# A change to a kernel

A Trainium2 kernel in raw Bass. Each change is traced through the code before it is run; then its result is given, and at the end why.

## The inputs

From the reference program:

~~~python
kernel_name = 'mk_dlrm_tower_d1_rec_r8_db43e5'
~~~

The reference program's inputs, by name, type and shape:

~~~text
r_dense_x: float32 [512, 128]
ids: int32 [512, 26]
tbl_0: float32 [1000, 128]
tbl_1: float32 [1250, 128]
tbl_2: float32 [1250, 128]
tbl_3: float32 [12500, 128]
tbl_4: float32 [1000, 128]
tbl_5: float32 [1250, 128]
tbl_6: float32 [12500, 128]
tbl_7: float32 [1000, 128]
tbl_8: float32 [125000, 128]
tbl_9: float32 [1250, 128]
tbl_10: float32 [1250, 128]
tbl_11: float32 [1000, 128]
tbl_12: float32 [1000, 128]
tbl_13: float32 [1000, 128]
tbl_14: float32 [1250, 128]
tbl_15: float32 [1000, 128]
tbl_16: float32 [12500, 128]
tbl_17: float32 [1000, 128]
tbl_18: float32 [12500, 128]
tbl_19: float32 [12500, 128]
tbl_20: float32 [1250, 128]
tbl_21: float32 [1250, 128]
tbl_22: float32 [12500, 128]
tbl_23: float32 [1000, 128]
tbl_24: float32 [1250, 128]
tbl_25: float32 [12500, 128]
W_top1: float32 [479, 512]
b_top1: float32 [512]
W_top2: float32 [512, 256]
b_top2: float32 [256]
W_top3: float32 [256, 1]
~~~

## The kernel

This version passes the check below. Parts that the changes do not touch are left out, as marked.

~~~python
from contextlib import ExitStack
import numpy as np
import concourse.bass as bass
from concourse import mybir
P = 128
B = 512
D = 128
N_FIELDS = 26
N_SLOTS = 27
N1, N2 = 512, 256
TILES = B // P
Q = 4
G = P // Q
PAD = 32
ONEHOT = [0, 4, 7, 11, 12, 13, 15, 17, 23, 1]
FIELD_ROWS = [1000] * 9 + [1250]
CHUNKS = [-(-n // P) for n in FIELD_ROWS]
MAX_CHUNKS = max(CHUNKS)
GATHERED = [f for f in range(N_FIELDS) if f not in ONEHOT]
# ... lines 20 to 33 stand in the diff
WEIGHTS = 6 * 16
REST = 4
NJ = N_SLOTS - 1
SET_G = 8
HALF = Q // 2
SETS = G // SET_G
GRAM_BANKS = 3
RECTS = [(1, 2)] + [(j, 3) for j in range(3, N_SLOTS, 3)]
NC = 3
# ... lines 43 to 52 stand in the diff
assert N_PACKED <= NC * P
ACT_RECTS_EARLY = [8, 7, 6]
ACT_RECTS_LATE = [5, 4]
LAST_CHUNKS = (2, 1, 0)
assert rect_at(7) <= 2 * P and rect_at(5) <= P and rect_at(6) >= P
EARLY_J = RECTS[6][0] - 1
ALU = mybir.AluOpType
ACT = mybir.ActivationFunctionType
F32 = mybir.dt.float32
F16 = mybir.dt.float16
F32R = mybir.dt.float32r
BF16 = mybir.dt.bfloat16
I32 = mybir.dt.int32
def tower(nc, dense, ids, ids_by_field, tables, w1_pairs, w1_dense, b1, w2, b2, w3, out):
    with ExitStack() as ctx:
        def sb(name, shape, dt=F32):
            return ctx.enter_context(nc.sbuf_tensor(name, shape, dt))
        def psum(name, shape):
            return ctx.enter_context(nc.psum_tensor(name, shape, F32))
        def sem(name):
            return ctx.enter_context(nc.semaphore(name))
        ids_sb = sb("ids_sb", [P, TILES, N_FIELDS], I32)
        dense_sb = sb("dense_sb", [P, TILES, D])
        rows = sb("rows", [P, TILES, NG, D])
        xt = sb("xt", [P, TILES, P, PAD])
        dense_t = sb("dense_t", [P, TILES, P])
        gram_sb = sb("gram_sb", [P, NJ, G])
        pairs = sb("pairs", [P, NJ, PAD])
        packed = sb("packed", [P, NC * P])
        pairs_t = sb("pairs_t", [P, NC, P])
        h1 = sb("h1", [P, N1 // P, P])
        h2 = sb("h2", [P, N2 // P, P])
        y_sb = sb("y_sb", [P, TILES])
        w1p_sb = sb("w1p_sb", [P, NC, N1])
        w1d_sb = sb("w1d_sb", [P, N1])
        w2_sb = sb("w2_sb", [P, N1 // P, N2])
        w3_sb = sb("w3_sb", [P, N2 // P])
        b1_sb = sb("b1_sb", [P, N1 // P])
        b2_sb = sb("b2_sb", [P, N2 // P])
        ident = sb("ident", [P, P])
        zeros = sb("zeros", [P, B], BF16)
        row_of = sb("row_of", [P, MAX_CHUNKS], I32)
        field_of = sb("field_of", [P, NO], I32)
        row_f = sb("row_f", [P, MAX_CHUNKS])
# ... lines 97 to 103 stand in the diff
        low = sb("low", [P, 2, MAX_CHUNKS, D], F32R)
        tr_ps = [psum(f"tr_ps{i}", [P, 4, P]) for i in range(2)]
        gram_ps = [psum(f"gram_ps{i}", [P, 512]) for i in range(GRAM_BANKS)]
        act_ps = psum("act_ps", [P, 512])
        dve_ps = psum("dve_ps", [P, 512])
        top_ps = psum("top_ps", [P, 4, P])
        pick_ps = gram_ps[1:]
        ids_ps_dve = [dve_ps, gram_ps[0]]
        ids_ps_act = [act_ps[:], top_ps[:].rearrange("p c n -> p (c n)")]
        h1_ps = [act_ps[:, 0:P], act_ps[:, P:2 * P], dve_ps[:, 0:P], dve_ps[:, P:2 * P]]
        h1_ps_last = [act_ps[:, 0:P], tr_ps[1][:, 0, :], dve_ps[:, 0:P], tr_ps[0][:, 0, :]]
        back_ps_last = [gram_ps[2][:, 0:P], gram_ps[1][:, 0:P], gram_ps[0][:, 0:P]]
        h2_ps = [top_ps[:, 0, :], top_ps[:, 1, :]]
        h2_ps_last = [act_ps[:, 0:P], dve_ps[:, 0:P]]
        y_ps = top_ps[:, 2, 0:1]
        ids_in = sem("ids_in")
        dense_in = sem("dense_in")
# ... lines 121 to 127 stand in the diff
        row_ready = sem("row_ready")
# ... lines 129 to 137 stand in the diff
        onehot_dve = sem("onehot_dve")
        onehot_act = sem("onehot_act")
        low_ready = sem("low_ready")
        pick_done = sem("pick_done")
        pick_out = sem("pick_out")
        dense_ready = sem("dense_ready")
        dense_out = sem("dense_out")
        tr_ready = sem("tr_ready")
        tr_out_dve = sem("tr_out_dve")
        tr_out_act = sem("tr_out_act")
        gram_ready = sem("gram_ready")
        gram_out_dve = sem("gram_out_dve")
        gram_out_act = sem("gram_out_act")
        pairs_ready = sem("pairs_ready")
        packed_dve = sem("packed_dve")
        packed_act = sem("packed_act")
# ... lines 154 to 156 left out
        back_ready = sem("back_ready")
        back_out_dve = sem("back_out_dve")
        back_out_act = sem("back_out_act")
        h1_ready = sem("h1_ready")
        h1_out_dve = sem("h1_out_dve")
        h1_out_act = sem("h1_out_act")
        h2_ready = sem("h2_ready")
        h2_out_dve = sem("h2_out_dve")
        h2_out_act = sem("h2_out_act")
        y_ready = sem("y_ready")
        y_out = sem("y_out")
        stored = sem("stored")
# ... lines 169 to 183 stand in the diff
            ni = j0 + nj - 1
            to = packed[:, rect_at(r):rect_at(r) + nj * ni].rearrange("p (j i) -> p j i", j=nj)
            return to, pairs[:, j0 - 1:j0 - 1 + nj, 0:ni]
        @block.sync
        def _(sp):
            sp.dma_start(ids_sb[:], ids.rearrange("(p t) f -> p t f", t=TILES)).then_inc(ids_in, 16)
            for o, f in enumerate(ONEHOT):
                if o >= TABLES:
                    sp.wait_ge(low_ready, REST * (o - TABLES + 1))
                sp.dma_start(table[:, o % TABLES, 0:CHUNKS[o]], tables[f].rearrange("(p c) d -> p c d", c=CHUNKS[o])
                             ).then_inc(table_in[o % TABLES], 16)
                if o == TABLES - 1:
                    sp.dma_start(dense_sb[:], dense.rearrange("(p t) d -> p t d", t=TILES)).then_inc(dense_in, 16)
                if o == WEIGHTS_AFTER:
                    sp.dma_start(w1p_sb[:], w1_pairs).then_inc(weights_in, 16)
                    sp.dma_start(w1d_sb[:], w1_dense).then_inc(weights_in, 16)
                    sp.dma_start(w2_sb[:], w2.rearrange("(c k) n -> k c n", k=P)).then_inc(weights_in, 16)
                    sp.dma_start(w3_sb[:], w3).then_inc(weights_in, 16)
                    sp.dma_start(b1_sb[:], b1).then_inc(weights_in, 16)
                    sp.dma_start(b2_sb[:], b2).then_inc(weights_in, 16)
            sp.wait_ge(y_out, TILES)
            sp.dma_start(out.rearrange("(p t) o -> p (t o)", t=TILES), y_sb[:]).then_inc(stored, 16)
            sp.wait_ge(stored, 16)
        @block.gpsimd
        def _(pool):
            pool.memset(ident[:], 0.0).then_inc(ident_zero, 1)
            pool.iota(field_of[:], pattern=[[1, NO]], base=0, channel_multiplier=0).then_inc(row_ready, 1)
            pool.iota(row_of[:], pattern=[[P, MAX_CHUNKS]], base=0, channel_multiplier=1).then_inc(row_ready, 1)
# ... lines 212 to 221 stand in the diff
                                                ).then_inc(gathered[t][n], 16)
        @block.scalar
        def _(act):
            act.dma_start(field_ids[:], ids_by_field).then_inc(field_ids_in, 16)
            def picked(o):
                act.wait_ge(pick_done, o + 1)
                act.activation(xt[:, :, :, NG + 1 + o], pick_ps[o % 2][:].rearrange("d (t p) -> d t p", t=TILES),
                               ACT.Copy).then_inc(pick_out, 1)
# ... lines 230 to 243 stand in the diff
                act.activation(pairs_t[:, 0:NC - 1, :].rearrange("k c p -> k (c p)"), gram_ps[0][:, 0:(NC - 1) * P],
                               ACT.Copy).then_inc(back_out_act, 1)
            def back_last(c, n):
                act.wait_ge(last_back_ready, n)
                act.activation(pairs_t[:, c, :], back_ps_last[c], ACT.Copy).then_inc(last_back_out[c], 1)
            def first_layer(n):
                act.wait_ge(h1_ready, n * (N1 // P))
                for m in (0, 1):
                    act.activation(h1[:, m, :], h1_ps[m], ACT.Relu, bias=b1_sb[:, m:m + 1]).then_inc(h1_out_act, 1)
            def second_layer(n):
                act.wait_ge(h2_ready, n)
                for m in (0, 1):
                    last = act.activation(h2[:, m, :], h2_ps[m], ACT.Relu, bias=b2_sb[:, m:m + 1])
# ... lines 257 to 263 stand in the diff
                    act.activation(*rect(r), ACT.Copy)
                act.wait_ge(pairs_ready, 2 * n + 1)
# ... lines 266 to 296 stand in the diff
                act.wait_ge(distance_ready, o + 1)
# ... lines 298 to 307 stand in the diff
                if o == 2:
                    act.wait_ge(dense_ready, 1)
# ... lines 310 to 324 stand in the diff
                if r == 7:
                    last.then_inc(last_packed_act, 1)
            back_last(2, 1)
            act.wait_ge(pairs_ready, 2 * TILES + 1)
            for r in ACT_RECTS_LATE:
                act.activation(*rect(r), ACT.Copy).then_inc(last_packed_act, 1)
            back_last(0, 3)
            second_layer(TILES - 1)
            for k, m in enumerate((0, 1)):
                act.wait_ge(h1_ready, (TILES - 1) * (N1 // P) + 2 * k + 1)
                act.activation(h1[:, m, :], h1_ps_last[m], ACT.Relu, bias=b1_sb[:, m:m + 1]).then_inc(h1_out_act, 1)
            third_layer(TILES - 1)
            act.wait_ge(h2_ready, TILES)
            act.activation(h2[:, 0, :], h2_ps_last[0], ACT.Relu, bias=b2_sb[:, 0:1]).then_inc(h2_out_act, 1)
            third_layer(TILES)
        @block.vector
        def _(dve):
            dve.memset(zeros[:], 0.0).then_inc(zeros_ready, 1)
# ... lines 343 to 392 stand in the diff
            def pack(n):
                dve.wait_ge(pairs_ready, 2 * n + 1)
                for r in range(len(RECTS)):
                    if r not in ACT_RECTS_EARLY + ACT_RECTS_LATE:
                        last = dve.tensor_copy(*rect(r))
                last.then_inc(packed_dve, 1)
            def back(n):
                dve.wait_ge(back_ready, n)
                dve.tensor_copy(pairs_t[:, NC - 1, :], gram_ps[1][:, 0:P]).then_inc(back_out_dve, 1)
            def first_layer(n):
                dve.wait_ge(h1_ready, n * (N1 // P))
# ... lines 404 to 430 stand in the diff
            dve.tensor_copy(pairs_t[:, 1, :], back_ps_last[1]).then_inc(last_back_out[1], 1)
            for k, m in enumerate((2, 3)):
                dve.wait_ge(h1_ready, (TILES - 1) * (N1 // P) + 2 * k + 2)
                dve.tensor_scalar(h1[:, m, :], h1_ps_last[m], b1_sb[:, m:m + 1], 0.0, ALU.add, ALU.max
                                  ).then_inc(h1_out_dve, 1)
            dve.wait_ge(h2_ready, TILES + 1)
            dve.tensor_scalar(h2[:, 1, :], h2_ps_last[1], b2_sb[:, 1:2], 0.0, ALU.add, ALU.max
# ... lines 438 to 496 stand in the diff
            def dense_part(t, parts=range(N1 // P)):
                if t:
                    pe.wait_ge(h1_out_act, 2 * t)
                    pe.wait_ge(h1_out_dve, 2 * t)
                ps = h1_banks(t)
                for m in parts:
# ... lines 503 to 508 stand in the diff
                    last = pe.transpose(gram_ps[0][:, c * P:(c + 1) * P] if c < NC - 1 else gram_ps[1][:, 0:P],
                                        packed[:, c * P:(c + 1) * P], ident[:])
                last.then_inc(back_ready, 1)
            def back_last(c):
                if c == 2:
                    pe.wait_ge(last_packed_act, 1)
                elif c == 1:
                    pe.wait_ge(last_packed_act, 2)
                else:
                    pe.wait_ge(last_packed_act, 3)
                    pe.wait_ge(packed_dve, TILES)
                pe.transpose(back_ps_last[c], packed[:, c * P:(c + 1) * P], ident[:]).then_inc(last_back_ready, 1)
            def first_layer_last(c, last):
                pe.wait_ge(last_back_out[c], 1)
                for m in (0, 2, 1, 3):
                    made = pe.matmul(h1_ps_last[m], w1p_sb[:, c, m * P:(m + 1) * P], pairs_t[:, c, :],
                                     start=False, stop=last, skip_group_check=True)
                    if last:
                        made.then_inc(h1_ready, 1)
            def h1_banks(t):
                return h1_ps_last if t == TILES - 1 else h1_ps
            def first_layer(t, parts):
                pe.wait_ge(back_out_act, t + 1)
                pe.wait_ge(back_out_dve, t + 1)
                for m in parts:
                    for c in range(NC):
# ... lines 535 to 550 stand in the diff
                for c, m in ((0, 0), (0, 1), (2, 0), (2, 1), (1, 0), (3, 0), (1, 1), (3, 1)):
                    if c % 2 and m == 0:
                        pe.wait_ge((h1_out_act, h1_out_dve)[c // 2], 2 * t + 2)
                    last = pe.matmul(h2_ps_last[m], w2_sb[:, c, m * P:(m + 1) * P], h1[:, c, :],
                                     start=(c == 0), stop=(c == 3))
                    if c == 3:
                        last.then_inc(h2_ready, 1)
            def third_layer(t):
                pe.wait_ge(h2_out_act, t + 1)
                if t:
                    pe.wait_ge(y_out, t)
                for c in range(N2 // P):
                    if t == TILES - 1 and c == 1:
                        pe.wait_ge(h2_out_dve, 1)
                    last = pe.matmul(y_ps, h2[:, c, :], w3_sb[:, c:c + 1], start=(c == 0),
                                     stop=(c == N2 // P - 1))
                last.then_inc(y_ready, 1)
# ... lines 568 to 635 stand in the diff
def kernel(**inputs):
    import concourse.bacc as bacc
    from concourse.bass_utils import run_bass_kernel_spmd as run
    a = {k: np.ascontiguousarray(v) for k, v in inputs.items()}
    w1 = a["W_top1"]
    n_pairs = N_SLOTS * (N_SLOTS - 1) // 2
    w1_pairs = np.zeros((P, NC, N1), w1.dtype)
    for r, (j0, nj) in enumerate(RECTS):
        for j in range(j0, j0 + nj):
            for i in range(j):
                c, k = divmod(rect_at(r) + (j - j0) * (j0 + nj - 1) + i, P)
                w1_pairs[k, c] = w1[pair_row(i, j)]
    laid = {
        "dense": a["r_dense_x"],
        "ids": a["ids"],
        "ids_by_field": np.ascontiguousarray(
            a["ids"].reshape(Q, G, TILES, N_FIELDS).transpose(3, 2, 1, 0).reshape(N_FIELDS, B)[ONEHOT]),
        "w1_pairs": w1_pairs,
        "w1_dense": np.ascontiguousarray(w1[n_pairs:]),
        "b1": np.ascontiguousarray(a["b_top1"].reshape(N1 // P, P).T),
        "w2": a["W_top2"],
        "b2": np.ascontiguousarray(a["b_top2"].reshape(N2 // P, P).T),
        "w3": np.ascontiguousarray(a["W_top3"].reshape(N2 // P, P).T),
    }
    for f in range(N_FIELDS):
        laid[f"table{f}"] = a[f"tbl_{f}"]
    for o, f in enumerate(ONEHOT):
        rows = np.zeros((CHUNKS[o] * P, D), a[f"tbl_{f}"].dtype)
        rows[0:len(a[f"tbl_{f}"])] = a[f"tbl_{f}"]
        laid[f"table{f}"] = np.ascontiguousarray(rows.reshape(CHUNKS[o], P, D).transpose(1, 0, 2)).reshape(CHUNKS[o] * P, D)
    nc = bacc.Bacc("TRN2", target_bir_lowering=False, num_devices=1)
    ap = {k: nc.dram_tensor(k, v.shape, mybir.dt.from_np(v.dtype), kind="ExternalInput").ap() for k, v in laid.items()}
    out = nc.dram_tensor("y", (B, 1), F32, kind="ExternalOutput").ap()
    tower(nc, ap["dense"], ap["ids"], ap["ids_by_field"], [ap[f"table{f}"] for f in range(N_FIELDS)],
          ap["w1_pairs"], ap["w1_dense"], ap["b1"], ap["w2"], ap["b2"], ap["w3"], out)
    return run(nc, [laid], core_ids=[0]).results[0]["y"]
~~~

## The check

Each version is built for the chip and then run in the instruction-level simulator with its race detector on. The run must end, and the outputs must be finite and agree with the reference within bounds. A version can fail by a data race, a semaphore race, a deadlock, NaN or inf, wrong values, a read of memory that it has not written, or a refusal by the build. The simulator fills memory that was never written with NaN and refuses most reads of bytes that still belong to an earlier tile. The race detector takes semaphore waits and drains, with what follows from them, as order. Queue order serves between TensorE's matmuls and transposes, except in the row-tile case below; on another engine it does not order a compute instruction's write after an earlier compute instruction's read, whatever the distance. It also counts as data races, when nothing orders them, two engines on one PSUM bank and 32-partition quadrant, reads included; two matmuls from different row tiles of one tiling mode into one bank and quadrant; and two Pool instructions in which different Q7 cores both read or both write the same 16 partitions, the cores being counted from each operand's start partition. A wait on an engine's compute instruction covers its earlier compute instructions. Most reads of SBUF or PSUM bytes last written under another tensor's name are refused, padding included.

## Change 1, to the kernel above

~~~diff
--- before.py
+++ after.py
@@ -20,14 +20,15 @@
 NG = len(GATHERED)
 NO = len(ONEHOT)
 SLOT_FIELD = [N_FIELDS] + GATHERED + ONEHOT
-FULL_BANKS = (NG - 1) // 4
-BANK_SLOTS = [range(4 * n + 1, 4 * n + 5) for n in range(FULL_BANKS)]
-BANK_SLOTS += [slots for slots in (range(4 * FULL_BANKS + 1, NG), range(NG, NG + 1)) if slots]
-NT = len(BANK_SLOTS)
-TR_OUT = [(NT + 1) // 2, NT // 2]
-DVE_CHUNKS = {8: ((0, 1), (2, 3, 4)), 10: ((0, 1, 2), (3, 4, 5))}
-SHARED_COLS = {8: 192, 10: 368}
-DVE_PARTS = 3
+BANKS = [range(n, n + 4) for n in range(1, NG + 1, 4)]
+LAST_BANKS = BANKS[:-1] + [range(NG - 3, NG), range(NG, NG + 1)]
+BANK_SLOTS = [BANKS] * (TILES - 1) + [LAST_BANKS]
+TR_BEFORE = [sum(len(banks) for banks in BANK_SLOTS[:t]) for t in range(TILES + 1)]
+TR_OUT = [[sum((len(banks) + 1 - p) // 2 for banks in BANK_SLOTS[:t]) for t in range(TILES + 1)] for p in (0, 1)]
+DVE_CHUNKS = [6 if o % 2 == 0 else 5 for o in range(NO - 1)] + [7]
+DVE_BEFORE = [sum(DVE_CHUNKS[:o]) for o in range(NO + 1)]
+SPREAD_AT = (0, 32)
+SPREAD_ROWS = SPREAD_AT[1] + NO
 WARM_UP = (4, 10)
 WEIGHTS_AFTER = 3
 TABLES = 2
@@ -43,10 +44,6 @@
 def rest_pieces(o):
     at = [CHUNKS[o] * r // REST for r in range(REST + 1)]
     return [slice(at[r], at[r + 1]) for r in range(REST)]
-def shared(o):
-    return DVE_CHUNKS[CHUNKS[o]][-1][-1] + 1
-def act_cols(o):
-    return (CHUNKS[o] - shared(o)) * B - SHARED_COLS[CHUNKS[o]]
 def rect_at(r):
     return sum(nj * (j0 + nj - 1) for j0, nj in RECTS[:r])
 N_PACKED = rect_at(len(RECTS))
@@ -97,7 +94,8 @@
         row_neg = sb("row_neg", [P, MAX_CHUNKS])
         field_ids = sb("field_ids", [NO, B], I32)
         field_ids16 = sb("field_ids16", [P, B], F16)
-        select = sb("select", [P, NO, P], F16)
+        first = sb("first", [P, P], F16)
+        select = sb("select", [SPREAD_ROWS, NO, P], F16)
         onehot = sb("onehot", [P, 2, MAX_CHUNKS, B], F32R)
         table = sb("table", [P, TABLES, MAX_CHUNKS, D])
         high = sb("high", [P, 2, MAX_CHUNKS, D], F32R)
@@ -121,7 +119,7 @@
         weights_in = sem("weights_in")
         field_ids_in = sem("field_ids_in")
         table_in = [sem(f"table_in{i}") for i in range(TABLES)]
-        gathered = [[sem(f"gathered{t}_{n}") for n in range(NT)] for t in range(TILES)]
+        gathered = [[sem(f"gathered{t}_{n}") for n in range(len(BANK_SLOTS[t]))] for t in range(TILES)]
         zeros_ready = sem("zeros_ready")
         ident_zero = sem("ident_zero")
         ident_ready = sem("ident_ready")
@@ -129,9 +127,11 @@
         pad_zero = sem("pad_zero")
         row_f_ready = sem("row_f_ready")
         row_neg_ready = sem("row_neg_ready")
+        first_ready = sem("first_ready")
         select_ready = sem("select_ready")
         ids16_zero = sem("ids16_zero")
         ids16_ready = sem("ids16_ready")
+        ids16_again = sem("ids16_again")
         ids_spread = sem("ids_spread")
         distance_ready = sem("distance_ready")
         high_ready = sem("high_ready")
@@ -169,15 +169,15 @@
         block = ctx.enter_context(nc.Block())
         def gram_block(s, q):
             return gram_sb[PAD * q:PAD * q + NJ, :, s * SET_G:(s + 1) * SET_G]
-        def gram_block_ps(s, q):
-            v = gram_ps[s % GRAM_BANKS][PAD * q:PAD * q + NJ, 0:SET_G * HALF * NJ]
+        def gram_block_ps(t, s, q):
+            v = gram_ps[(t * SETS + s) % GRAM_BANKS][PAD * q:PAD * q + NJ, 0:SET_G * HALF * NJ]
             v = v.rearrange("i (g n) -> i g n", g=SET_G)
             r = q % HALF
             return v[:, :, r * NJ:(r + 1) * NJ].rearrange("i g j -> i j g")
         def group_order(bank, w):
             return bank[:, 0:w, :].rearrange("d s (q g) -> d g q s", q=Q)
         def tile_slots(t, n):
-            slots = BANK_SLOTS[n]
+            slots = BANK_SLOTS[t][n]
             return xt[:, t, :, slots[0]:slots[-1] + 1].rearrange("d (g q) s -> d g q s", q=Q)
         def rect(r):
             j0, nj = RECTS[r]
@@ -212,10 +212,12 @@
             pool.wait_ge(ident_zero, 1)
             pool.affine_select(out=ident[:], in_=ident[:], compare_op=ALU.not_equal, fill=1.0, base=0,
                                pattern=[[-1, P]], channel_multiplier=1).then_inc(ident_ready, 1)
+            for t in (2, 3):
+                pool.memset(xt[:, t, :, N_SLOTS:PAD], 0.0).then_inc(pad_zero, 1)
             pool.wait_ge(ids_in, 16)
             for t in range(TILES):
-                for n in range(NT):
-                    for s in BANK_SLOTS[n]:
+                for n in range(len(BANK_SLOTS[t])):
+                    for s in BANK_SLOTS[t][n]:
                         f = SLOT_FIELD[s]
                         pool.indirect_dma_start(rows[:, t, s - 1, :], None, tables[f],
                                                 bass.IndirectOffsetOnAxis(ids_sb[:, t, f:f + 1], 0)
@@ -230,14 +232,14 @@
             def transposed(t, banks):
                 for n in banks:
                     if n % 2 == 1:
-                        act.wait_ge(tr_ready, t * NT + (n + 1))
-                        act.activation(tile_slots(t, n), group_order(tr_ps[1], len(BANK_SLOTS[n])), ACT.Copy
+                        act.wait_ge(tr_ready, TR_BEFORE[t] + n + 1)
+                        act.activation(tile_slots(t, n), group_order(tr_ps[1], len(BANK_SLOTS[t][n])), ACT.Copy
                                        ).then_inc(tr_out_act, 1)
             def gram(t, sets=range(SETS)):
                 for s in sets:
                     act.wait_ge(gram_ready, t * SETS + (s + 1))
                     for q in (0, 1):
-                        last = act.activation(gram_block(s, q), gram_block_ps(s, q), ACT.Copy)
+                        last = act.activation(gram_block(s, q), gram_block_ps(t, s, q), ACT.Copy)
                     last.then_inc(gram_out_act, 1)
             def back(n):
                 act.wait_ge(back_ready, n)
@@ -257,7 +259,7 @@
                 last.then_inc(h2_out_act, 1)
             def third_layer(n):
                 act.wait_ge(y_ready, n)
-                act.activation(y_sb[:, bass.ds(n - 1, 1)], y_ps, ACT.Copy).then_inc(y_out, 1)
+                act.activation(y_sb[:, n - 1:n], y_ps, ACT.Copy).then_inc(y_out, 1)
             def pack(n):
                 act.wait_ge(pairs_ready, 2 * n)
                 for r in ACT_RECTS_EARLY:
@@ -266,31 +268,13 @@
                 for r in ACT_RECTS_LATE:
                     last = act.activation(*rect(r), ACT.Copy)
                 last.then_inc(packed_act, 1)
-            def step(t, third):
-                if third:
-                    transposed(t, (0, 1))
-                pack(t)
-                if third:
-                    second_layer(t - 1)
-                back(t)
-                transposed(t, (2, 3))
-                if third:
-                    third_layer(t - 1)
-                transposed(t, range(4, NT))
-                first_layer(t)
-                gram(t)
-            def act_part(o, c):
-                cols = SHARED_COLS[CHUNKS[o]]
-                return (0, cols) if c == shared(o) else ((c - shared(o)) * B - cols, 0)
             def onehots(o):
-                part = onehot[:, o % 2].rearrange("k c b -> k (c b)")[:, CHUNKS[o] * B - act_cols(o):CHUNKS[o] * B]
+                part = onehot[:, o % 2, DVE_CHUNKS[o]:CHUNKS[o]]
                 act.wait_ge(ids_spread, o + 1)
                 if o >= 2:
                     act.wait_ge(pick_done, o - 1)
-                for c in range(shared(o), CHUNKS[o]):
-                    at, cols = act_part(o, c)
-                    last = act.activation(part[:, at:at + B - cols], ids_ps_act[o % 2][:, cols:], ACT.Abs,
-                                          bias=row_neg[:, c:c + 1])
+                for c in range(DVE_CHUNKS[o], CHUNKS[o]):
+                    last = act.activation(onehot[:, o % 2, c], ids_ps_act[o % 2], ACT.Abs, bias=row_neg[:, c:c + 1])
                 last.then_inc(distance_ready, 1)
                 act.wait_ge(table_in[o % TABLES], 16 * (o // TABLES + 1))
                 act.activation(high[:, o % 2, 0:CHUNKS[o]], table[:, o % TABLES, 0:CHUNKS[o]], ACT.Copy).then_inc(high_ready, 1)
@@ -298,10 +282,14 @@
                 act.activation(part, part.bitcast(F32), ACT.Relu, scale=-1.0, bias=1.0).then_inc(onehot_act, 1)
             act.wait_ge(row_f_ready, 1)
             act.activation(row_neg[:], row_f[:], ACT.Copy, scale=-1.0).then_inc(row_neg_ready, 1)
+            act.wait_ge(field_ids_in, 16)
+            act.wait_ge(ids16_zero, 1)
+            act.activation(field_ids16[SPREAD_AT[1]:SPREAD_ROWS], field_ids[:], ACT.Copy).then_inc(ids16_again, 1)
+            act.activation(xt[:, 1, :, N_SLOTS:PAD], zeros[:, 0:1].rearrange("d (p s) -> d p s", p=1
+                                                                           ).to_broadcast([P, P, PAD - N_SLOTS]), ACT.Copy
+                           ).then_inc(pad_zero, 1)
             act.wait_ge(row_neg_ready, 1)
             for o in range(NO):
-                if o == NO - 1:
-                    transposed(0, (0, 1))
                 onehots(o)
                 if o >= 1:
                     picked(o - 1)
@@ -310,15 +298,36 @@
                     act.activation(xt[:, :, :, 0].rearrange("d t (g q) -> d t g q", q=Q),
                                    tr_ps[0][:, :, :].rearrange("d t (q g) -> d t g q", q=Q), ACT.Copy)
                     act.activation(dense_t[:], tr_ps[0][:, :, :], ACT.Copy).then_inc(dense_out, 1)
-            transposed(0, range(2, NT))
+                if o == NO - 2:
+                    transposed(0, (1,))
+                if o == NO - 1:
+                    transposed(0, (3,))
+            transposed(1, (1,))
             picked(NO - 1)
-            transposed(1, (0, 1))
+            transposed(1, (3,))
             act.wait_ge(pairs_ready, 1)
             gram(0)
+            pack(1)
+            gram(1)
+            back(1)
+            transposed(2, (1,))
             act.wait_ge(weights_in, WEIGHTS)
-            step(1, False)
-            with act.Fori(2, TILES) as t:
-                step(t, True)
+            pack(2)
+            first_layer(1)
+            second_layer(1)
+            back(2)
+            transposed(2, (3,))
+            third_layer(1)
+            first_layer(2)
+            gram(2)
+            pack(3)
+            transposed(3, (1,))
+            second_layer(2)
+            back(3)
+            third_layer(2)
+            transposed(3, (3,))
+            first_layer(3)
+            gram(3)
             act.wait_ge(pairs_ready, 2 * TILES)
             for r in ACT_RECTS_EARLY:
                 last = act.activation(*rect(r), ACT.Copy)
@@ -343,50 +352,61 @@
             dve.wait_ge(row_ready, 2)
             dve.tensor_copy(row_f[:], row_of[:]).then_inc(row_f_ready, 1)
             dve.wait_ge(row_f_ready, 1)
-            dve.tensor_scalar(select[:], field_of[:].rearrange("k (o p) -> k o p", p=1
-                                                               ).to_broadcast([P, NO, P]),
-                              row_f[:, 0:1], None, ALU.is_equal).then_inc(select_ready, 1)
+            dve.tensor_scalar(first[:], field_of[:, 0:1].to_broadcast([P, P]), row_f[:, 0:1], None, ALU.is_equal
+                              ).then_inc(first_ready, 1)
             dve.memset(field_ids16[:], 0.0).then_inc(ids16_zero, 1)
+            dve.memset(xt[:, 0, :, N_SLOTS:PAD], 0.0).then_inc(pad_zero, 1)
             dve.wait_ge(field_ids_in, 16)
             dve.wait_ge(ids16_zero, 1)
             dve.tensor_copy(field_ids16[0:NO], field_ids[:]).then_inc(ids16_ready, 1)
+            for at, n in zip(SPREAD_AT, (SPREAD_AT[1], NO)):
+                last = dve.tensor_scalar(select[at:at + n], field_of[0:n].rearrange("k (o p) -> k o p", p=1
+                                                                                    ).to_broadcast([n, NO, P]),
+                                         row_f[0:n, 0:1], None, ALU.is_equal)
+            last.then_inc(select_ready, 1)
             def transposed(t, banks):
                 for n in banks:
                     if n % 2 == 0:
-                        dve.wait_ge(tr_ready, t * NT + (n + 1))
-                        dve.tensor_copy(tile_slots(t, n), group_order(tr_ps[0], len(BANK_SLOTS[n]))
+                        dve.wait_ge(tr_ready, TR_BEFORE[t] + n + 1)
+                        dve.tensor_copy(tile_slots(t, n), group_order(tr_ps[0], len(BANK_SLOTS[t][n]))
                                         ).then_inc(tr_out_dve, 1)
+            def onehots(o, chunks):
+                for c in chunks:
+                    dve.tensor_tensor(onehot[:, o % 2, c], ids_ps_dve[o % 2][:], row_f[:, c:c + 1].to_broadcast([P, B]),
+                                      ALU.is_equal).then_inc(onehot_dve, 1)
+            def rest(o, piece):
+                b = o % 2
+                dve.tensor_tensor(low[:, b, piece], table[:, o % TABLES, piece], high[:, b, piece].bitcast(F32),
+                                  ALU.subtract).then_inc(low_ready, 1)
+            dve.wait_ge(ids_spread, 1)
+            onehots(0, range(DVE_CHUNKS[0]))
             for o in range(NO):
-                b = o % 2
-                if o == NO - 1:
-                    transposed(0, (0, 1))
-                dve.wait_ge(ids_spread, o + 1)
-                if o >= 2:
-                    dve.wait_ge(pick_done, o - 1)
-                for cs in DVE_CHUNKS[CHUNKS[o]]:
-                    shape = [P, len(cs), B]
-                    dve.tensor_tensor(onehot[:, b, cs[0]:cs[-1] + 1],
-                                      ids_ps_dve[b][:].rearrange("k (c b) -> k c b", c=1).to_broadcast(shape),
-                                      row_f[:, cs[0]:cs[-1] + 1].rearrange("k (c b) -> k c b", b=1
-                                                                                ).to_broadcast(shape),
-                                      ALU.is_equal).then_inc(onehot_dve, 1)
-                sh, cols = shared(o), SHARED_COLS[CHUNKS[o]]
-                dve.tensor_scalar(onehot[:, b, sh, 0:cols], ids_ps_dve[b][:, 0:cols], row_f[:, sh:sh + 1], None, ALU.is_equal).then_inc(onehot_dve, 1)
-                if o < TILES:
-                    dve.memset(xt[:, o, :, N_SLOTS:PAD], 0.0).then_inc(pad_zero, 1)
                 dve.wait_ge(high_ready, o + 1)
-                for c in rest_pieces(o):
-                    dve.tensor_tensor(low[:, b, c], table[:, o % TABLES, c], high[:, b, c].bitcast(F32),
-                                      ALU.subtract).then_inc(low_ready, 1)
+                if o + 1 < NO:
+                    dve.wait_ge(ids_spread, o + 2)
+                for r, piece in enumerate(rest_pieces(o)):
+                    rest(o, piece)
+                    if o + 1 < NO:
+                        if r == 0 and o >= 1:
+                            dve.wait_ge(pick_done, o)
+                        onehots(o + 1, (r,))
+                if o + 1 < NO:
+                    onehots(o + 1, range(REST, DVE_CHUNKS[o + 1]))
+                if o == NO - 3:
+                    transposed(0, (0,))
+                if o == NO - 2:
+                    transposed(0, (2,))
             def gram(t, sets=range(SETS)):
                 for s in sets:
                     dve.wait_ge(gram_ready, t * SETS + (s + 1))
                     for q in (2, 3):
-                        last = dve.tensor_copy(gram_block(s, q), gram_block_ps(s, q))
+                        last = dve.tensor_copy(gram_block(s, q), gram_block_ps(t, s, q))
                     last.then_inc(gram_out_dve, 1)
             def squares(n):
                 dve.wait_ge(gram_out_act, n * SETS)
                 dve.wait_ge(gram_out_dve, n * SETS)
+                if n > 1:
+                    dve.wait_ge(packed_act, n - 1)
                 for j in (slice(EARLY_J, NJ), slice(0, EARLY_J)):
                     dve.transpose(pairs[:, j].rearrange("p j i -> p (j i)"), gram_sb[:, j].rearrange("p j g -> p (j g)")
                                   ).then_inc(pairs_ready, 1)
@@ -404,27 +424,32 @@
                 for m in (2, 3):
                     dve.tensor_scalar(h1[:, m, :], h1_ps[m], b1_sb[:, m:m + 1], 0.0, ALU.add, ALU.max
                                       ).then_inc(h1_out_dve, 1)
-            transposed(0, range(2, NT))
+            transposed(1, (0,))
             dve.memset(packed[:, N_PACKED:], 0.0)
             dve.memset(gram_sb[:], 0.0).then_inc(pairs_ready, 1)
-            transposed(1, (0, 1))
+            transposed(1, (2,))
             dve.wait_ge(pairs_ready, 1)
             gram(0)
-            dve.wait_ge(weights_in, WEIGHTS)
             squares(1)
             pack(1)
+            gram(1)
             back(1)
-            transposed(1, range(2, NT))
+            transposed(2, (0,))
+            squares(2)
+            pack(2)
+            dve.wait_ge(weights_in, WEIGHTS)
             first_layer(1)
-            gram(1)
-            with dve.Fori(2, TILES) as t:
-                squares(t)
-                pack(t)
-                transposed(t, (0, 1))
-                back(t)
-                transposed(t, range(2, NT))
-                first_layer(t)
-                gram(t)
+            transposed(2, (2,))
+            back(2)
+            first_layer(2)
+            gram(2)
+            squares(3)
+            pack(3)
+            transposed(3, (0,))
+            back(3)
+            transposed(3, (2, 4))
+            first_layer(3)
+            gram(3)
             squares(TILES)
             pack(TILES)
             dve.wait_ge(last_back_ready, 2)
@@ -438,59 +463,66 @@
                               ).then_inc(h2_out_dve, 1)
         @block.tensor
         def _(pe):
+            def spread_first():
+                pe.wait_ge(first_ready, 1)
+                pe.wait_ge(ids16_ready, 1)
+                pe.wait_ge(ids16_again, 1)
+                for ps in (ids_ps_dve[0], ids_ps_act[0]):
+                    last = pe.matmul(ps[:], first[:], field_ids16[:], start=True, stop=True)
+                last.then_inc(ids_spread, 1)
             def spread(o):
-                for ps in (ids_ps_dve[o % 2], ids_ps_act[o % 2]):
-                    last = pe.matmul(ps[:], select[:, o, :], field_ids16[:], start=True, stop=True)
+                for at, ps in zip(SPREAD_AT, (ids_ps_dve[o % 2], ids_ps_act[o % 2])):
+                    last = pe.matmul(ps[:], select[at:at + NO, o, :], field_ids16[at:at + NO, :], start=True, stop=True)
                 last.then_inc(ids_spread, 1)
-            def pick(o, part):
+            def pick_high(o, chunks):
                 b = o % 2
-                if part == 0:
-                    if o >= 2:
-                        pe.wait_ge(pick_out, o - 1)
-                    pe.wait_ge(high_ready, o + 1)
-                    weights = high[:, b]
-                else:
-                    weights = low[:, b]
-                for c in range(CHUNKS[o]):
-                    if part == 0:
-                        if c < shared(o):
-                            made = [c in cs for cs in DVE_CHUNKS[CHUNKS[o]]].index(True) + 1
-                        else:
-                            made = DVE_PARTS
-                            pe.wait_ge(onehot_act, o + 1)
-                        pe.wait_ge(onehot_dve, DVE_PARTS * o + made)
-                    elif c in [piece.start for piece in rest_pieces(o)]:
-                        pe.wait_ge(low_ready, REST * o + [piece.start for piece in rest_pieces(o)].index(c) + 1)
-                    last = pe.matmul(pick_ps[b][:], weights[:, c, :], onehot[:, b, c, :],
-                                     start=(c == 0 and part == 0), stop=(c == CHUNKS[o] - 1 and part == 1))
-                if part == 1:
+                for c in chunks:
+                    if c == 0:
+                        if o >= 2:
+                            pe.wait_ge(pick_out, o - 1)
+                        pe.wait_ge(high_ready, o + 1)
+                    if c < DVE_CHUNKS[o]:
+                        pe.wait_ge(onehot_dve, DVE_BEFORE[o] + c + 1)
+                    elif c == DVE_CHUNKS[o]:
+                        pe.wait_ge(onehot_act, o + 1)
+                    pe.matmul(pick_ps[b][:], high[:, b, c, :], onehot[:, b, c, :], start=(c == 0), stop=False,
+                              skip_group_check=True)
+            def pick_low(o, r):
+                b = o % 2
+                pe.wait_ge(low_ready, REST * o + r + 1)
+                piece = rest_pieces(o)[r]
+                for c in range(piece.start, piece.stop):
+                    last = pe.matmul(pick_ps[b][:], low[:, b, c, :], onehot[:, b, c, :], start=False,
+                                     stop=(c == CHUNKS[o] - 1), skip_group_check=True)
+                if r == REST - 1:
                     last.then_inc(pick_done, 1)
             def transposes(t, banks):
                 for n in banks:
-                    pe.wait_ge(gathered[t][n], 16 * len(BANK_SLOTS[n]))
-                    out_of = (tr_out_dve, tr_out_act)[n % 2]
-                    before = t * TR_OUT[n % 2] + n // 2
+                    slots = BANK_SLOTS[t][n]
+                    pe.wait_ge(gathered[t][n], 16 * len(slots))
+                    before = TR_OUT[n % 2][t] + n // 2
                     if before:
-                        pe.wait_ge(out_of, before)
+                        pe.wait_ge((tr_out_dve, tr_out_act)[n % 2], before)
                     elif n == 0:
                         pe.wait_ge(dense_out, 1)
-                    for s in BANK_SLOTS[n]:
-                        last = pe.transpose(tr_ps[n % 2][:, s - BANK_SLOTS[n][0], :], rows[:, t, s - 1, :], ident[:])
+                    for s in slots:
+                        last = pe.transpose(tr_ps[n % 2][:, s - slots[0], :], rows[:, t, s - 1, :], ident[:])
                     last.then_inc(tr_ready, 1)
             def gram(t):
-                pe.wait_ge(tr_out_dve, (t + 1) * TR_OUT[0])
-                pe.wait_ge(tr_out_act, (t + 1) * TR_OUT[1])
+                pe.wait_ge(tr_out_dve, TR_OUT[0][t + 1])
+                pe.wait_ge(tr_out_act, TR_OUT[1][t + 1])
                 for s in range(SETS):
-                    if s >= GRAM_BANKS:
-                        pe.wait_ge(gram_out_act, t * SETS + s - GRAM_BANKS + 1)
-                        pe.wait_ge(gram_out_dve, t * SETS + s - GRAM_BANKS + 1)
+                    n = t * SETS + s
+                    if n >= GRAM_BANKS:
+                        pe.wait_ge(gram_out_act, n - GRAM_BANKS + 1)
+                        pe.wait_ge(gram_out_dve, n - GRAM_BANKS + 1)
                     for k in range(SET_G):
                         g = s * SET_G + k
                         for h in range(Q // HALF):
                             pair = xt[:, t, Q * g + HALF * h:Q * g + HALF * (h + 1), :]
                             weights = pair.rearrange("d q i -> d (q i)")[:, 0:(HALF - 1) * PAD + NJ]
                             at = h * HALF * PAD
-                            last = pe.matmul(gram_ps[s % GRAM_BANKS][at:at + (HALF - 1) * PAD + NJ,
+                            last = pe.matmul(gram_ps[n % GRAM_BANKS][at:at + (HALF - 1) * PAD + NJ,
                                                                      k * HALF * NJ:(k + 1) * HALF * NJ],
                                              weights, pair[:, :, 1:N_SLOTS], start=True, stop=True)
                     last.then_inc(gram_ready, 1)
@@ -503,6 +535,8 @@
                     pe.matmul(ps[m], w1d_sb[:, m * P:(m + 1) * P], dense_t[:, t, :],
                               start=(m % 2 == 0 or t == TILES - 1), stop=False, skip_group_check=True)
             def back(t):
+                pe.wait_ge(gram_out_act, max(t + 1, 2) * SETS)
+                pe.wait_ge(gram_out_dve, max(t + 1, 2) * SETS)
                 pe.wait_ge(packed_act, t + 1)
                 pe.wait_ge(packed_dve, t + 1)
                 for c in range(NC):
@@ -535,16 +569,17 @@
                         last = pe.matmul(h1_banks(t)[m], w1p_sb[:, c, m * P:(m + 1) * P], pairs_t[:, c, :],
                                          start=False, stop=(c == NC - 1), skip_group_check=True)
                     last.then_inc(h1_ready, 1)
-            def second_layer(t):
+            def second_layer(t, parts=range(N2 // P)):
                 if t:
                     pe.wait_ge(y_out, t)
                 pe.wait_ge(h1_out_act, 2 * t + 2)
                 pe.wait_ge(h1_out_dve, 2 * t + 2)
-                for m in range(N2 // P):
+                for m in parts:
                     for c in range(N1 // P):
                         last = pe.matmul(h2_ps[m], w2_sb[:, c, m * P:(m + 1) * P], h1[:, c, :],
                                          start=(c == 0), stop=(c == N1 // P - 1))
-                last.then_inc(h2_ready, 1)
+                    if m == N2 // P - 1:
+                        last.then_inc(h2_ready, 1)
             def second_layer_last(t):
                 pe.wait_ge(h1_out_act, 2 * t + 1)
                 pe.wait_ge(h1_out_dve, 2 * t + 1)
@@ -568,68 +603,74 @@
             pe.wait_ge(zeros_ready, 1)
             for _ in range(WARM_UP[0]):
                 pe.matmul(tr_ps[1][:].rearrange("p s n -> p (s n)"), zeros[:, 0:P], zeros[:], start=True, stop=True)
-            pe.wait_ge(select_ready, 1)
-            pe.wait_ge(ids16_ready, 1)
-            spread(0)
+            spread_first()
             for _ in range(WARM_UP[1]):
                 pe.matmul(tr_ps[1][:].rearrange("p s n -> p (s n)"), zeros[:, 0:P], zeros[:], start=True, stop=True)
+            pe.wait_ge(select_ready, 1)
             spread(1)
-            for o in range(NO - 1):
-                pick(o, 0)
+            pick_high(0, range(CHUNKS[0]))
+            for o in range(NO):
                 if o + 2 < NO:
                     spread(o + 2)
-                pick(o, 1)
-                if o == NO - 3:
-                    transposes(0, (0, 1))
-                if o == NO - 2:
-                    transposes(0, (2, 3))
+                for r in range(REST):
+                    pick_low(o, r)
+                    if o + 1 < NO:
+                        pick_high(o + 1, (r,))
+                if o + 1 < NO:
+                    pick_high(o + 1, range(REST, CHUNKS[o + 1]))
                 if o == 1:
                     pe.wait_ge(ident_ready, 1)
                     pe.wait_ge(dense_in, 16)
                     for t in range(TILES):
                         last = pe.transpose(tr_ps[0][:, t, :], dense_sb[:, t, :], ident[:])
                     last.then_inc(dense_ready, 1)
-            pick(NO - 1, 0)
-            transposes(0, range(4, NT))
-            pick(NO - 1, 1)
-            transposes(1, (0, 1))
+                if o == NO - 4:
+                    transposes(0, (0, 1))
+                if o == NO - 3:
+                    transposes(0, (2, 3))
+                if o == NO - 2:
+                    transposes(1, (0, 1))
+            transposes(1, (2, 3))
             pe.wait_ge(pad_zero, TILES)
             pe.wait_ge(pick_out, NO)
             gram(0)
-            for t in range(1, TILES):
-                if t == 1:
-                    pe.wait_ge(weights_in, WEIGHTS)
-                    dense_part(0)
-                    transposes(1, (2, 3))
-                    back(0)
-                else:
-                    transposes(t, (0, 1))
-                    dense_part(t - 1)
-                    second_layer(t - 2)
-                    back(t - 1)
-                    if t == TILES - 1:
-                        third_layer(t - 2)
-                        first_layer(t - 1, (0, 2))
-                    transposes(t, (2, 3))
-                    if t < TILES - 1:
-                        third_layer(t - 2)
-                if t < TILES - 1:
-                    first_layer(t - 1, (0, 2))
-                    transposes(t, range(4, NT))
-                first_layer(t - 1, (1,))
-                if t == TILES - 1:
-                    transposes(t, range(4, NT))
-                first_layer(t - 1, (3,))
-                gram(t)
-            second_layer(TILES - 2)
-            dense_part(TILES - 1, (0, 2, 1, 3))
-            for c in LAST_CHUNKS:
-                back_last(c)
+            pe.wait_ge(weights_in, WEIGHTS)
+            dense_part(0, (0, 1))
+            gram(1)
+            transposes(2, (0, 1))
+            back(0)
+            dense_part(0, (2, 3))
+            first_layer(0, range(N1 // P))
+            transposes(2, (2,))
+            dense_part(1)
+            second_layer(0)
+            back(1)
+            transposes(2, (3,))
+            third_layer(0)
+            first_layer(1, range(N1 // P))
+            gram(2)
+            transposes(3, (0, 1))
+            dense_part(2)
+            second_layer(1)
+            back(2)
+            third_layer(1)
+            first_layer(2, (0, 2))
+            transposes(3, (2, 3))
+            first_layer(2, (1,))
+            transposes(3, (4,))
+            first_layer(2, (3,))
+            gram(3)
+            dense_part(3, (0, 2, 1, 3))
+            second_layer(2, (0,))
+            back_last(2)
+            second_layer(2, (1,))
+            back_last(1)
+            back_last(0)
             for c in LAST_CHUNKS:
                 first_layer_last(c, c == LAST_CHUNKS[-1])
-            third_layer(TILES - 2)
-            second_layer_last(TILES - 1)
-            third_layer(TILES - 1)
+            third_layer(2)
+            second_layer_last(3)
+            third_layer(3)
 def pair_row(i, j):
     a, b = sorted((SLOT_FIELD[i], SLOT_FIELD[j]))
     return a * (2 * N_SLOTS - a - 1) // 2 + (b - a - 1)
~~~

### Trace

1. Diff inventory.
 - Constants: `BANK_SLOTS` is now per tile, with `TR_BEFORE`, `TR_OUT`, `DVE_CHUNKS`, `DVE_BEFORE`, `SPREAD_AT`.
 - Buffers: new `first`; `select` has 42 partitions.
 - Semaphores: new `first_ready`, `ids16_again`; `gathered` is sized per tile.
 - `gram_ps` rotates by `t * SETS + s`.
 - Pool, Act and DVE share the pad memsets.
 - `onehots` splits by whole chunks; the DVE interleaves `rest(o)` with `onehots(o+1)`.
 - The tile loops are unrolled by hand on Act and DVE.
 - PE: `spread_first`, two-row-tile `spread`, `pick_high`/`pick_low`, new waits in `back`, split `second_layer`, new order.

2. Constants. NG=16, so `BANKS` is 1-4, 5-8, 9-12, 13-16. The last tile has 1-4, 5-8, 9-12, 13-15, 16. `TR_BEFORE`=[0,4,8,12,17]; `TR_OUT[0]`=[0,2,4,6,9]; `TR_OUT[1]`=[0,2,4,6,8]. `DVE_CHUNKS`=6,5,6,5,6,5,6,5,6,7 and `DVE_BEFORE`=0,6,11,17,22,28,33,39,44,50,57. All slots 1 to 16 are covered once per tile.

3. Space. The new bytes are 256 per partition. Large items: xt 65536, onehot 40960, rows 32768, table+high+low 30720. With all others the sum is 207216 against about 212,800. This fits with about 5,600 bytes over.

4. Is `first` right? `field_of[:, 0:1]` is 0 everywhere, and `row_f[:,0]` is the partition, so only row 0 is 1. The K=128 matmul gives row 0 of `field_ids16`, field 0. Rows outside 0:10 and 32:42 are zero from the memset. PE waits `first_ready`, `ids16_ready`, `ids16_again`, so every row is written and stable.

5. Is `select` right at rows 32:42? Inputs are `field_of[0:10]` and `row_f[0:10]`, output at 32, so select[32+k,o]=(o==k). Act writes `field_ids16[32:42]` from `field_ids[0:10]` after `ids16_zero`. Both starts are multiples of 32 and the span is 10. All inputs start in quadrant 0. IDs up to 1249 are exact in F16. `select_ready` sits on the later op, which covers the first.

6. Do the two row tiles collide? `spread` writes `ids_ps_dve` from rows 0:10 and `ids_ps_act` from rows 32:42, always distinct banks. Each bank always sees the same row tile; the full-row users before and after are separated by readers. For example spread(2) comes after `pick_high(0, ...)` waited `onehot_dve` 6 and `onehot_act` 1. `ids_spread` is only on the second matmul; the Trainium skill (TensorE) says matmuls complete in program order, also across tiles, and the check's wait rule covers earlier ones. That settles the DVE's read.

7. Pads. Pool writes t=2,3, Act t=1, DVE t=0; PE waits `pad_zero` 4, the total. Act reads `zeros`, written by the DVE before `row_f`, and Act waited `row_f_ready`. Shape [P,128,5] matches.

8. One-hot pipeline, o=0. DVE makes chunks 0-5 of o=0, then rest(0,r) with onehots(1,(r,)), then chunk 4. PE runs pick_high(0), spread(2), pick_low(0,0) on `low_ready` 1, pick_high(1,(0,)) on `high_ready` 2 and `onehot_dve` 7. Counts agree.

9. Middle, o=5. DVE waits `high_ready` 6, `ids_spread` 7 (spread(6), PE iteration 4), then `pick_done` 5 before onehots(6): picks 0-4 are finished, so buffer 0's pick 4 reader is out. `low[:,1]` was read by pick 3; Act waited `pick_done` 4 before `high_ready` 6. PE's pick_high(6,(0,)) waits `pick_out` 5, from picked(4), which follows Act onehots(5). Nothing circular. spread(7) overwrites banks of 5, whose readers pick_high(5) already awaited.

10. Last, o=9. Pieces of 10 chunks are 0-2,2-5,5-7,7-10. DVE chunks 0-6 count to 57, Act makes 7-9 and `onehot_act` 10. PE's low reads wait `low_ready` 37 to 40. SP's table reload for o=9 waits `low_ready` 32, rest(7). Closed.

11. Early transposes. transposes(0,(0,1)) follow PE iteration 6, after `dense_out`. Bank 2 waits `tr_out_dve` 1, which the DVE gives after iteration 7; that needs `pick_done` 7 and `ids_spread` 9, both already issued. Bank 3 waits `tr_out_act` 1, which Act gives after picked(7), `pick_done` 8, also issued. transposes(1,(0,1)) wait 2 and 2: DVE after iteration 8, Act after picked(8), `pick_done` 9, before that point in PE. No cycle.

12. Gram banks. n=0..3 use 0,1,2,0; 4..7 use 1,2,0,1; 8..11 use 2,0,1,2; 12..15 use 0,1,2,0. Each waits n-2 outs. Do `back` transposes in banks 0 and 1 hit unread gram data? back(0) and back(1) wait 8 outs, back(2) 12. Do grams overwrite unread back data? gram(2) follows first_layer(1), waiting `back_out` 2; gram(3) follows first_layer(2). back(1) follows first_layer(0). Closed by those waits.

13. gram_sb and pairs, on an engine where queue order does not cover write after read. DVE gram(1) writes `gram_sb` after squares(1) read it, with pack(1)'s `wait_ge(pairs_ready, 3)` between. Act's pack waits the same. squares(2) rewrites `pairs`: DVE's pack(1) reads are covered by `gram_out_dve` 8, since gram(1) follows pack(1), and Act's by `packed_act` 1. squares(3) and squares(4) repeat with 12/2 and 16/3. `packed` is rewritten by pack(2) only after back(1) waited `back_ready` 1 on both engines.

14. Deadlock walk, tiles 1-2. PE gram(1) n=7 waits 5 outs; both engines reach gram(1) after pack(1), needing only gram(0). back(0) waits 8 outs and packed 1: given. transposes(2,(2,)) waits `tr_out_dve` 5, DVE right after back(1). dense_part(1) waits h1 outs of 2: Act pack(2) needs squares(2), available; both then pass h1_ready 4. second_layer(0), back(1), transposes(2,(3,)) on `tr_out_act` 5, third_layer(0) on `h2_out_act` 1 follow. Act's third_layer(1) gets y_ready 1, first_layer(2) gets h1_ready 8, then gram(2).

15. Tile 3. back(2) needs gram outs 12 and packed 3; squares(3) and pack(3) precede back(3) on both engines. Act's second_layer(2) has h2_ready 2 before PE's back(2). transposes(3,(2,3)) wait 7 and 7, bank 4 waits `tr_out_dve` 8, DVE's transposed(3,(2,4)) first copy. gram(3) waits 9 and 8. All supplied.

16. PSUM layers. dense_part(0,(0,1)) starts act_ps with m=0, m=1 without start finds clear bits; dve_ps with m=2 likewise. Only gram and tr banks are touched between. The split second_layer(2) starts m=1 in top_ps after m=0 is complete, so cleared bits harm nothing. dense_part(3) in tr_ps follows gram(3)'s tr outs. `pairs_t`, `h1` and `h2` rewrites follow h1_ready 12, h2_ready and y_ready waits. The last semaphore names lie in left-out lines 154 to 156, unchanged by the diff.

17. Forecast: no fault is found. The riskiest new access is the DVE's read of `ids_ps_dve` signalled only by the row-32 matmul, closed by in-order matmul completion and `last.then_inc(ids_spread, 1)`; next is the DVE rewrite of `pairs`, closed by `dve.wait_ge(gram_out_dve, n * SETS)`. The version is expected to pass.

Verdict before the run: it passes the check (chance of passing: 86 in 100).

### Result

The version passed the check. It also gave the right result on a Trainium2 chip.

## Why change 1 passed

A near version failed with a data race:

~~~text
RaceCondition: Single-core race (core 0)
WRITE(select) without proper synchronization with prior op WRITE(select) which is DVE instruction #7, but this WRITE is only synchronized with DVE instructions through #4.
Prior Instruction I-549 : DVE TensorScalarPtr out=[dt.float16@select_set:[[1280, 42], [1, 1280]]] in=[dt.int32@field_of_set:[[10, 42], [1, 10], [0, 128]], dt.float32@row_f_set:[[10, 42], [1, 1]]] op0=AluOpType.is_equal reverse0=False op1=AluOpType.bypass reverse1=False apply_transpose=False is_tensor_scalar_addr=False is_scalar_tensor_tensor=False is_tensor_tensor_scan=False negate_second_output=False 
[cut]
~~~

From that version to this one:

~~~diff
--- before.py
+++ after.py
@@ -360,10 +360,9 @@
             dve.wait_ge(ids16_zero, 1)
             dve.tensor_copy(field_ids16[0:NO], field_ids[:]).then_inc(ids16_ready, 1)
-            dve.tensor_scalar(select[:], field_of[0:SPREAD_ROWS].rearrange("k (o p) -> k o p", p=1
-                                                                           ).to_broadcast([SPREAD_ROWS, NO, P]),
-                              row_f[0:SPREAD_ROWS, 0:1], None, ALU.is_equal)
-            dve.tensor_scalar(select[SPREAD_AT[1]:SPREAD_ROWS], field_of[0:NO].rearrange("k (o p) -> k o p", p=1
-                                                                           ).to_broadcast([NO, NO, P]),
-                              row_f[0:NO, 0:1], None, ALU.is_equal).then_inc(select_ready, 1)
+            for at, n in zip(SPREAD_AT, (SPREAD_AT[1], NO)):
+                last = dve.tensor_scalar(select[at:at + n], field_of[0:n].rearrange("k (o p) -> k o p", p=1
+                                                                                    ).to_broadcast([n, NO, P]),
+                                         row_f[0:n, 0:1], None, ALU.is_equal)
+            last.then_inc(select_ready, 1)
             def transposed(t, banks):
                 for n in banks:
@@ -537,4 +536,6 @@
                               start=(m % 2 == 0 or t == TILES - 1), stop=False, skip_group_check=True)
             def back(t):
+                pe.wait_ge(gram_out_act, max(t + 1, 2) * SETS)
+                pe.wait_ge(gram_out_dve, max(t + 1, 2) * SETS)
                 pe.wait_ge(packed_act, t + 1)
                 pe.wait_ge(packed_dve, t + 1)
~~~

The easiest place to break was the building of `select`, because two DVE instructions write it with no wait between them. The near version wrote `select[:]`, all 42 partitions, and then wrote `select[SPREAD_AT[1]:SPREAD_ROWS]`, rows 32 to 41, again. Its message names WRITE(select) against a prior WRITE(select). The printed prior operand spans 42 partitions, and the later write is synchronized with DVE only through #4, while the prior one is #7. The later write is cut off, but is most likely the row-32 one.

The rule is the checker's, shown by the message: DVE queue order alone does not order two overlapping writes.

In this version `zip(SPREAD_AT, (SPREAD_AT[1], NO))` gives `select[0:32]` and `select[32:42]`. The two are disjoint, so no order between them is needed. The two waits that the same diff adds to `back` touch no write of `select`; they concern the PSUM banks of step 12. `last.then_inc(select_ready, 1)` sits on the second, and by the check's rule a wait on it covers the earlier one. PE's `pe.wait_ge(select_ready, 1)` stands before `spread(1)`, the first reader. Rows 10 to 31 are written though no `spread` reads them.

What the overlap would do on a chip was not run. The Trainium skill, on VectorE, calls a same-engine read-after-write unsafe without a wait. It also gives a model in which an instruction whose output starts in another quadrant than the last output to that memory is held until earlier Vector instructions have finished. By that model the row-32 write would be held, but the checker does not count this as order.

The trace in hindsight. The forecast was right. Step 5 comes nearest: it puts the second output at 32 and `select_ready` on the later op. It never asks whether the two writes overlap, nor states that the first stops at row 31, and that is what the near version's failure turned on.

The space sum of 207216 bytes, the semaphore counts and the bank rotation all recount correctly. Step 15 has one slip: "squares(3) and pack(3) precede back(3) on both engines". `squares` exists only on DVE; Act has `pack(3)`, which waits on `pairs_ready` 6 and 7. The conclusion stands. Step 16 mentions left-out lines 154 to 156 but does not rest on them. The pass settles the checker's view of the `pairs` rewrite that step 17 doubted.

To carry over. When one buffer is built by two DVE instructions with no wait between them, work out the partition and column range of each output and confirm that the two writes do not overlap, as well as checking that the reader waits on the later one.
